# A change to a kernel

A Trainium2 kernel in raw Bass. Each change is traced through the code before it is run; then its result is given, and at the end why.

## The inputs

From the reference program:

~~~python
kernel_name = 'mk_hybrid_d2_jaxref_r8_948e2f'
~~~

The reference program's inputs, by name, type and shape:

~~~text
L0_attn_a_x: float32 [2, 1024, 128]
L0_attn_a_query_proj: float32 [16, 64, 128]
L0_attn_a_key_proj: float32 [128, 64]
L0_attn_a_value_proj: float32 [128, 64]
L0_attn_a_output_proj: float32 [128, 16, 64]
L0_attn_b_w_q: float32 [16, 64, 128]
L0_attn_b_w_k: float32 [16, 64, 128]
L0_attn_b_w_v: float32 [16, 64, 128]
L0_attn_b_w_o: float32 [128, 1024]
L0_ffn_weight: float32 [128, 128]
L0_ffn_bias: float32 [128]
L1_attn_a_Wq: float32 [128, 16, 64]
L1_attn_a_Wkv_down: float32 [128, 32]
L1_attn_a_Wk_up: float32 [32, 16, 64]
L1_attn_a_Wv_up: float32 [32, 16, 64]
L1_attn_a_Wout: float32 [16, 64, 128]
L1_attn_b_Q_w: float32 [16, 128, 64]
L1_attn_b_Q_b: float32 [16, 64]
L1_attn_b_K_w: float32 [16, 128, 64]
L1_attn_b_K_b: float32 [16, 64]
L1_attn_b_V_w: float32 [16, 128, 64]
L1_attn_b_V_b: float32 [16, 64]
L1_attn_b_O_w: float32 [16, 64, 128]
L1_attn_b_O_b: float32 [128]
L1_ffn_router: float32 [128, 8]
L1_ffn_experts_gate: float32 [8, 128, 64]
L1_ffn_experts_up: float32 [8, 128, 64]
L1_ffn_experts_down: float32 [8, 64, 128]
L1_ffn_shared_gate: float32 [128, 128]
L1_ffn_shared_up: float32 [128, 128]
L1_ffn_shared_down: float32 [128, 128]
~~~

## The kernel

This version passes the check below. Parts that the changes do not touch are left out, as marked.

~~~python
import numpy as np
import concourse.bass as bass
from concourse import mybir
from contextlib import ExitStack, contextmanager
F32 = mybir.dt.float32
F32R = mybir.dt.float32r
I32 = mybir.dt.int32
BF16 = mybir.dt.bfloat16
ALU = mybir.AluOpType
ACT = mybir.ActivationFunctionType
AX = mybir.AxisListType
B, S, D = 2, 1024, 128
# ... lines 13 to 18 left out
H, HD = 16, 64
PAIRS = H // 2
# ... lines 21 to 32 left out
QUARTERS = 4
# ... lines 34 to 36 left out
def phase(nc):
    semaphores = []
    with ExitStack() as ctx:
        def sem(name):
            semaphores.append(nc.alloc_semaphore(name=name))
# ... lines 42 to 56 left out
def setup_phase(nc, m, a, dram):
    with phase(nc) as (ctx, sem):
# ... lines 59 to 65 left out
        at, latent_weights = 2048, []
        for width in (D, LATENT, LATENT, D):
            latent_weights.append(m.scratch[0:HD, at:at + H * width].rearrange("p (h c) -> p h c", c=width))
# ... lines 69 to 192 left out
        for one in step:
            link(one(), behind=len(parts) - 1)
    link.settle()
    for one in last:
        one().then_inc(ready, 1)
def norm_phase(nc, m, tag, add, linear=False):
    with phase(nc) as (ctx, new_sem):
# ... lines 200 to 239 left out
        def _(dve):
# ... lines 241 to 257 left out
            def normalise(g):
                for t in range(g * TPG, (g + 1) * TPG):
                    last = nc.vector.tensor_scalar(xn[:, t, :], m.x[:, t, :], mv[:, t, 0:1], rstd[:, t:t + 1],
                                                   ALU.subtract, ALU.mult)
                last.then_inc(normed, 1)
            add_and_measure(y_back if add else None, 0)
            if linear:
                for g in range(0, GROUPS, 2):
                    normalise(g)
                    normalise(g + 1)
# ... lines 268 to 272 left out
            for g in range(GROUPS):
                normalise(g)
# ... lines 275 to 286 left out
    "a2": dict(q="wq_latent", k="kv_down4", v="kv_down2", o="wo_latent"),
    "a3": dict(q="wq3", k="wk3", v="wv3", o="wo3"),
}
def weights_of(a, tag):
    return a.weights[int(tag[1]) % 2]
def load_weights(sp, a, dram, tag, landed):
    w, names = weights_of(a, tag), LAYERS[tag]
    for dst, name in ((w.q, names["q"]), (w.k, names["k"]), (w.v, names["v"]), (w.o, names["o"])):
        src = dram[name][0:QUADS] if name in ("wq_latent", "wo_latent") else dram[name]
        if len(src.shape) == 3:
            sp.dma_start(dst[:, 0:src.shape[0], :], src.rearrange("n p c -> p n c")).then_inc(landed, 16)
        else:
            sp.dma_start(dst[:, 0, :], src).then_inc(landed, 16)
def attention_phase(nc, m, a, tag, dram, after, causal, biased=False, shared=False):
    with phase(nc) as (ctx, new_sem):
        def sem(name):
            return new_sem(f"{name}_{tag}")
        next_in, bias_in, bias_scaled = sem("next_in"), sem("bias_in"), sem("bias_scaled")
        cleared = sem("cleared")
        bias_mm, bias_out = sem("bias_mm"), sem("bias_out")
        small_mm, small_out = sem("small_mm"), sem("small_out")
        rounded = sem("rounded")
        chunked, maxed, max_ready = sem("chunked"), sem("maxed"), sem("max_ready")
        scored, exped, summed = sem("scored"), sem("exped"), sem("summed")
        weighed, mixed_out = sem("weighed"), sem("mixed_out")
        inverted, normed = sem("inverted"), sem("normed")
        w = weights_of(a, tag)
        score = [m.ps[:, 0:2, :], m.ps[:, 2:4, :]]
        chunk_ps, mix, small = m.ps[:, 4:6, :], m.ps[:, 6, :], m.ps[:, 7, :]
        HEADS = (slice(0, HD), slice(HD, P))
        SCALE = HD ** -0.5
        ITEMS = PAIRS * B
        QT = S // P
        steps = [(s, k) for s in range(2) for k in range((s + 1) * TPG if causal else QT)]
        NS = len(steps)
        unit_steps = [[j for j, (s, _) in enumerate(steps) if s == half] for half in range(2)]
        chunks = []
        for t in range(QT):
            keys = (t + 1) * P if causal else S
            for part, lo in enumerate(range(0, keys, BANK)):
                chunks.append((t, part, lo, min(lo + BANK, keys)))
        split_max = [any(part for t, part, _, _ in chunks if t // TPG == s) for s in range(2)]
        last_chunk = [max(c for c, (t, _, _, _) in enumerate(chunks) if t // TPG == s) for s in range(2)]
        TOTAL = ITEMS * NS
        def step(g):
            i, j = divmod(g, NS)
            s, k = steps[j]
            return i, s, k, max(0, k - s * TPG) * P if causal else 0
        def first_step(i, s):
            return i * NS + unit_steps[s][0]
        def end_step(i, s):
            return i * NS + unit_steps[s][-1] + 1
# ... lines 339 to 345 stand in the diff
        else:
            when = {("top", 0): -2, ("top", 1): 6, ("total", 0): 11, ("out", 0): 18, ("total", 1): 19, ("out", 1): 26}
            when |= {("q", 0): -15, ("q", 1): -12}
        uses = [(i * NS + at, kind, i, part) for i in range(ITEMS) for (kind, part), at in when.items()]
        if shared:
            uses += [(at, kind, b, part) for kind, b, part, at in
                     (("k", 0, 0, -20), ("k", 0, 1, -19), ("v", 0, 0, -18), ("k", 1, 0, -17), ("k", 1, 1, -16),
                      ("v", 1, 0, -14))]
        uses.sort()
        use_of = {(kind, i, part): n for n, (_, kind, i, part) in enumerate(uses)}
        uses_at = {}
        for n, (g, kind, i, part) in enumerate(uses):
            uses_at.setdefault(g, []).append((n, kind, i, part))
        FIRST = uses[0][0]
        LAST = uses[-1][0] + 1
        BEGIN = FIRST - FIRST % 2
        rounds = [(kind, i, part) for _, kind, i, part in uses if kind in "qk"]
        round_of = {one: n for n, one in enumerate(rounds)}
        def key_slot(i, ring):
            return i % B if shared else i % ring
        def value_columns(head):
            return slice(0, HD) if shared else HEADS[head]
        def sums_until(g):
            return sum(1 for x in range(min(g, TOTAL - 1) + 1) if step(x)[2] > 0)
        sums_done = []
        for g in range(TOTAL):
            sums_done.append((sums_done[-1] if sums_done else 0) + (step(g)[2] > 0))
        ring_slot = [n - 1 for n in sums_done]
        step_of_ring = [g for g in range(TOTAL) if step(g)[2] > 0]
        def probabilities(g):
            i, s, k, _ = step(g)
            return a.sums[:, unit(i, s) % 2] if k == 0 else a.p[:, ring_slot[g] % RING]
        block = ctx.enter_context(nc.Block())
        @block.sync
        def _(sp):
            if biased:
                sp.dma_start(a.qk_bias[:], dram["qk_bias"].rearrange("n p c -> p n c")).then_inc(bias_in, 16)
                for n in range(PAIRS):
                    sp.dma_start(a.v_bias[:, n, :], dram["v_bias"][n]).then_inc(bias_in, 16)
                sp.wait_ge(bias_in, (1 + PAIRS) * 16)
            if after:
                load_weights(sp, a, dram, after, next_in)
                sp.wait_ge(next_in, 4 * 16)
        @block.tensor
        def _(pe):
            def scores(g):
                i, s, k, lo = step(g)
                if g >= 2:
                    pe.wait_ge(exped, g - 1)
                if g == first_step(i, s):
                    pe.wait_ge(small_out, use_of["top", i, s] + 1)
                out, width = score[g % 2], BANK - lo
# ... lines 398 to 410 left out
            def chunk(c):
                i, (t, part, lo, hi) = c // NS, chunks[c % NS]
# ... lines 413 to 444 left out
            def use_small(n, kind, i, part):
# ... lines 446 to 457 left out
                elif kind == "top":
# ... lines 459 to 461 left out
                elif kind == "total":
# ... lines 463 to 477 left out
            for g in range(BEGIN, LAST, 2):
# ... lines 479 to 485 left out
                for use in uses_at.get(g, ()):
# ... lines 487 to 490 left out
                for use in uses_at.get(g + 1, ()):
                    use_small(*use)
        @block.scalar
        def _(act):
            def exps(g):
# ... lines 496 to 501 left out
                elif k == 0 and i > 0:
                    act.wait_ge(small_mm, use_of["total", i - 1, s] + 1)
# ... lines 504 to 511 left out
            def take_small(n, kind, i, part):
                act.wait_ge(small_mm, n + 1)
                if kind in "qk":
                    if i >= 3 and not (shared and kind == "k"):
                        act.wait_ge(scored, (i - 2) * NS)
# ... lines 517 to 527 left out
                elif kind == "v":
                    if shared:
                        last = act.activation(a.v[:, i, :, 0:HD], small.rearrange("p (t c) -> p t c", c=HD), ACT.Copy)
                    else:
                        if i >= 2:
                            act.wait_ge(weighed, (i - 1) * NS)
                        last = act.activation(a.v[:, i % 2, part * TPG:(part + 1) * TPG, :],
                                              small.rearrange("p (t c) -> p t c", c=P), ACT.Copy)
                elif kind == "top":
# ... lines 537 to 539 left out
                else:
                    if unit(i, part) >= 1:
                        act.wait_ge(inverted, QUARTERS * unit(i, part))
                    last = act.activation(a.total[:], small, ACT.Copy)
                last.then_inc(small_out, 1)
            for g in range(BEGIN, LAST, 2):
# ... lines 546 to 548 left out
                for n, kind, i, part in uses_at.get(g, ()):
# ... lines 550 to 556 left out
                for n, kind, i, part in uses_at.get(g + 1, ()):
# ... lines 558 to 560 left out
        def _(dve):
            v = nc.vector
            def row_max(c):
                i, (t, part, lo, hi) = c // NS, chunks[c % NS]
                s = t // TPG
                dve.wait_ge(chunked, c + 1)
                if split_max[s]:
                    out = a.half_max[:, part, t % TPG, :]
                    if part == 0 and t % TPG == 0 and unit(i, s) > 0:
                        dve.wait_ge(max_ready, unit(i, s))
                else:
                    out = a.neg_max[:, s, t % TPG, 0:P:HD]
                    if t % TPG == 0 and i >= 1:
                        dve.wait_ge(small_mm, use_of["top", i - 1, s] + 1)
                last = v.tensor_reduce(out, chunk_ps[:, :, 0:hi - lo], AX.X, ALU.max, negate=True)
                last.then_inc(maxed, 1)
                if c % NS == last_chunk[s]:
                    if split_max[s]:
                        if i >= 1:
                            dve.wait_ge(small_mm, use_of["top", i - 1, s] + 1)
                        dve.wait_ge(maxed, c + 1)
                        v.tensor_reduce(a.neg_max[:, s, :, 0:P:HD],
                                        a.half_max[:].rearrange("p a t h -> p t h a"), AX.X, ALU.min)\
                            .then_inc(max_ready, 1)
                    else:
                        dve.wait_ge(maxed, c + 1)
                        v.sem_inc(max_ready, 1)
            def invert(i, s, quarter):
                u, width = unit(i, s), BANK // QUARTERS
                cols = slice(quarter * width, (quarter + 1) * width)
                if quarter == 0:
                    dve.wait_ge(small_out, use_of["total", i, s] + 1)
                    if u >= 1:
                        dve.wait_ge(normed, u)
                v.reciprocal(a.inverse[:, cols], a.total[:, cols]).then_inc(inverted, 1)
            def add_out(n, i, s):
                dve.wait_ge(small_mm, n + 1)
                at = i % B * S + s * BANK
                v.tensor_tensor(m.y_t[:, at:at + BANK], m.y_t[:, at:at + BANK], small, ALU.add)\
                    .then_inc(small_out, 1)
            if biased:
                dve.wait_ge(bias_in, (1 + PAIRS) * 16)
                v.tensor_scalar(a.qk_bias[:, :, 0:1], a.qk_bias[:, :, 0:1], SCALE, None, ALU.mult)\
                    .then_inc(bias_scaled, 1)
                dve.wait_ge(bias_mm, 1)
                v.tensor_tensor(a.y_bias[:], m.o_bias[:], mix[:, 0:1], ALU.add).then_inc(bias_out, 1)
                dve.wait_ge(bias_out, 1)
            v.tensor_scalar(m.y_t[:], m.xn_t[:], 0.0, (a.y_bias if biased else m.no_bias)[:, 0:1],
                            ALU.mult, ALU.add).then_inc(cleared, 1)
            dve.wait_ge(cleared, 1)
            inverts_at = {}
            for i in range(ITEMS):
# ... lines 613 to 624 stand in the diff
        @block.gpsimd
        def _(pool):
            def round_off(n, kind, i, part):
                pool.wait_ge(small_out, n + 1)
                if i >= 2 and not (shared and kind == "k"):
                    pool.wait_ge(chunked, (i - 1) * NS)
                cols = slice(part * BANK, (part + 1) * BANK)
                if kind == "k":
                    src, dst = a.k[:, key_slot(i, 3), cols], a.k_near[:, key_slot(i, 2), cols]
                else:
                    src, dst = a.q[:, i % 3, cols], a.q_near[:, i % 2, cols]
                pool.tensor_copy(dst, src).then_inc(rounded, 1)
            def add_up(g):
                i, s, k, lo = step(g)
                pool.wait_ge(exped, g + 1)
                if k == 1:
                    pool.wait_ge(weighed, g)
                else:
                    pool.wait_ge(summed, sums_done[g] - 1)
                sums = a.sums[:, unit(i, s) % 2, :, lo:BANK]
                pool.tensor_tensor(sums, sums, probabilities(g)[:, :, lo:BANK], ALU.add).then_inc(summed, 1)
            def normalise(i, s):
                u = unit(i, s)
                pool.wait_ge(inverted, QUARTERS * (u + 1))
                pool.wait_ge(mixed_out, u + 1)
# ... lines 650 to 661 stand in the diff
def shape_constants(nc, pool, a, sem):
    blank, shaped = sem("blank"), sem("shaped")
    for buffer, value in ((a.later[:], 0.0), (a.tri_scores[:], 0.0), (a.tri_chunk[:], 0.0), (a.unit32[:], 0.0), (a.pick4_raw, 0.0)):
        pool.memset(buffer, value).then_inc(blank, 1)
    pool.wait_ge(blank, 5)
    for rows in (slice(0, HD), slice(HD, P)):
        pool.affine_select(out=a.later[rows], in_=a.later[rows], compare_op=ALU.is_ge, fill=MASKED, base=0,
                           pattern=[[-HD, 2], [1, P]], channel_multiplier=-1).then_inc(shaped, 1)
    pool.wait_ge(shaped, 2)
    for rows in QUADRANTS:
        pool.affine_select(out=a.tri_scores[rows], in_=a.tri_scores[rows], compare_op=ALU.is_ge, fill=MASKED, base=0,
                           pattern=[[LATENT, 4], [-1, P]], channel_multiplier=1).then_inc(shaped, 1)
        pool.affine_select(out=a.tri_chunk[rows], in_=a.tri_chunk[rows], compare_op=ALU.is_ge, fill=MASKED, base=0,
                           pattern=[[-LATENT, 4], [1, P]], channel_multiplier=-1).then_inc(shaped, 1)
        pool.affine_select(out=a.unit32[rows], in_=a.unit32[rows], compare_op=ALU.not_equal, fill=1.0, base=0,
                           pattern=[[-1, LATENT]], channel_multiplier=1).then_inc(shaped, 1)
        pool.affine_select(out=a.pick4_raw[rows], in_=a.pick4_raw[rows], compare_op=ALU.not_equal, fill=1.0, base=0,
                           pattern=[[0, P]], channel_multiplier=1).then_inc(shaped, 1)
    pool.wait_ge(shaped, 18)
    pool.tensor_copy(a.pick4[:], a.pick4_raw).then_inc(shaped, 1)
def stream_phase(nc, m, a, dram, after):
    with phase(nc) as (ctx, new_sem):
        def sem(name):
            return new_sem(f"{name}_stream")
        next_in = sem("next_in")
        small_mm, small_out = sem("small_mm"), sem("small_out")
        rounded = sem("rounded")
        chunked, maxed, max_ready = sem("chunked"), sem("maxed"), sem("max_ready")
        scored, exped, summed = sem("scored"), sem("exped"), sem("summed")
        weighed, mixed_out = sem("weighed"), sem("mixed_out")
        inverted, normed = sem("inverted"), sem("normed")
        norm_step, var_ready, std_ready, even_ready = (sem(n) for n in ("norm_step", "var_ready", "std_ready",
                                                                        "even_ready"))
        score = [m.ps[:, 0:2, :], m.ps[:, 2:4, :]]
        chunk_ps, mix, small = m.ps[:, 4:6, :], m.ps[:, 6, :], m.ps[:, 7, :]
        HEADS = (slice(0, HD), slice(HD, P))
        SCALE = HD ** -0.5
        QT = S // P
        layers = [dict(tag="a0", causal=False, shared=True), dict(tag="a1", causal=True, shared=False)]
        def steps_of(causal):
            return [(s, k) for s in range(2) for k in range((s + 1) * TPG if causal else QT)]
        def chunks_of(causal):
            return [(t, part, lo, min(lo + BANK, (t + 1) * P if causal else S)) for t in range(QT)
                    for part, lo in enumerate(range(0, (t + 1) * P if causal else S, BANK))]
        items, owners, all_steps, all_chunks, begins = [], [], [], [], []
        for n, layer in enumerate(layers):
            for b in range(B):
                for pair in range(PAIRS):
                    if pair == 0 or not layer["shared"]:
                        owners.append([])
                    owners[-1].append(len(items))
                    begins.append(len(all_steps))
                    all_steps += [(len(items), s, k) for s, k in steps_of(layer["causal"])]
                    all_chunks += [(len(items), *one) for one in chunks_of(layer["causal"])]
                    items.append((n, b, pair, len(owners) - 1))
        ITEMS, TOTAL = len(items), len(all_steps)
        begins.append(TOTAL)
        def layer_of(i):
            return layers[items[i][0]]
        def weights(i):
            return weights_of(a, layer_of(i)["tag"])
        def step(g):
            i, s, k = all_steps[g]
            return i, s, k, max(0, k - s * TPG) * P if layer_of(i)["causal"] else 0
        def tiles(i, s):
            return (s + 1) * TPG if layer_of(i)["causal"] else QT
        def first_step(i, s):
            return begins[i] + (tiles(i, 0) if s else 0)
        def end_step(i, s):
            return first_step(i, s) + tiles(i, s)
        def unit(i, s):
            return 2 * i + s
        def owner(i):
            return items[i][3]
        def starts_owner(i):
            return owners[owner(i)][0] == i
        def owner_done(o):
# ... lines 739 to 745 stand in the diff
                      ("q", 0): -15, ("q", 1): -12}
            if not layer_of(i)["shared"]:
                at |= {("k", 0): -16, ("k", 1): -13, ("v", 0): -8, ("v", 1): -7}
            elif starts_owner(i):
                at |= {("k", 0): -20, ("k", 1): -19, ("v", 0): -18}
            return at
        NORM_USES = {("back", 0): 2, ("back", 1): 4, ("turn", 0): 39, ("turn", 1): 41, ("line", 0): 43, ("line", 1): 45,
                     ("turn", 2): 54, ("turn", 3): 56}
        NORM_DVE = {("stats", 0): 4, ("stats", 1): 6, ("gather", 0): 8, ("invert", 0): 9, ("even", 0): 10,
                    ("even", 1): 11, ("stats", 2): 45, ("stats", 3): 47, ("gather", 1): 48, ("invert", 1): 50,
                    ("even", 2): 51, ("even", 3): 52} | {("quantise", n): 12 + n for n in range(26)}
        NORM_ACT = {("root", 0): 8, ("root", 1): 49}
        uses = [(begins[i] + at, kind, i, part) for i in range(ITEMS) for (kind, part), at in when(i).items()]
        norms = []
        for i, (n, b, pair, _) in enumerate(items):
            if n + 1 < len(layers) and pair == PAIRS - 1:
                norms.append((begins[i] + when(i)["out", 1], b))
        uses += [(start + at, kind, n, part) for n, (start, _) in enumerate(norms)
                 for (kind, part), at in NORM_USES.items()]
        uses.sort()
        use_of = {(kind, i, part): n for n, (_, kind, i, part) in enumerate(uses)}
        uses_at, dve_at, act_at = {}, {}, {}
        for n, (g, kind, i, part) in enumerate(uses):
            uses_at.setdefault(g, []).append((n, kind, i, part))
        for n, (start, _) in enumerate(norms):
            for (kind, part), at in NORM_DVE.items():
                dve_at.setdefault(start + at, []).append((kind, n, part))
            for (kind, part), at in NORM_ACT.items():
                act_at.setdefault(start + at, []).append((kind, n, part))
        FIRST, LAST = uses[0][0], uses[-1][0] + 1
        BEGIN = FIRST - FIRST % 2
        BY_VECTOR = ("out", "back", "line")
        rounds = [(kind, i, part) for _, kind, i, part in uses if kind in "qk"]
        round_of = {one: n for n, one in enumerate(rounds)}
        def value_columns(i, head):
            return slice(0, HD) if layer_of(i)["shared"] else HEADS[head]
        sums_done = []
        for g in range(TOTAL):
            sums_done.append((sums_done[-1] if sums_done else 0) + (step(g)[2] > 0))
        ring_slot = [n - 1 for n in sums_done]
        step_of_ring = [g for g in range(TOTAL) if step(g)[2] > 0]
        def probabilities(g):
            i, s, k, _ = step(g)
            return a.sums[:, unit(i, s) % 2] if k == 0 else a.p[:, ring_slot[g] % RING]
        BT = S // P
        evens = m.scratch[:, 0:S]
        even_tiles = evens.rearrange("p (t d) -> p t d", d=D)
        quant = [m.scratch[:, (1 + n) * S:(2 + n) * S] for n in range(4)]
        at = 5 * S
        scales, inverse_scales = m.scratch[:, at:at + BT * NQ], m.scratch[:, at + BT * NQ:at + 2 * BT * NQ]
        at += 2 * BT * NQ
# ... lines 797 to 807 left out
        def _(pe):
            def scores(g):
# ... lines 810 to 812 left out
                if g == first_step(i, s):
                    pe.wait_ge(small_out, use_of["top", i, s] + 1)
# ... lines 815 to 876 left out
            def use_small(n, kind, i, part):
# ... lines 878 to 883 left out
                elif kind == "top":
# ... lines 885 to 887 left out
                elif kind == "total":
# ... lines 889 to 914 left out
            for g in range(BEGIN, LAST, 2):
# ... lines 916 to 922 left out
                for use in uses_at.get(g, ()):
# ... lines 924 to 927 left out
                for use in uses_at.get(g + 1, ()):
                    use_small(*use)
        @block.scalar
        def _(act):
            def exps(g):
# ... lines 933 to 938 left out
                elif k == 0 and i > 0:
                    act.wait_ge(small_mm, use_of["total", i - 1, s] + 1)
# ... lines 941 to 948 left out
            def take_small(n, kind, i, part):
                act.wait_ge(small_mm, n + 1)
                if kind == "q":
                    if i >= 3:
                        act.wait_ge(scored, begins[i - 2])
# ... lines 954 to 967 left out
                elif kind == "top":
# ... lines 969 to 971 left out
                elif kind == "total":
                    if unit(i, part) >= 1:
                        act.wait_ge(inverted, QUARTERS * unit(i, part))
                    last = act.activation(a.total[:], small, ACT.Copy)
# ... lines 976 to 982 left out
            for g in range(BEGIN, LAST, 2):
# ... lines 984 to 986 left out
                for n, kind, i, part in uses_at.get(g, ()):
# ... lines 988 to 994 left out
                for n, kind, i, part in uses_at.get(g + 1, ()):
                    if kind not in BY_VECTOR:
                        take_small(n, kind, i, part)
                for one in (g, g + 1):
                    for _, n, part in act_at.get(one, ()):
                        root(n, part)
        @block.vector
        def _(dve):
            v = nc.vector
            link = chain(dve, norm_step)
            def row_max(c):
                i, t, part, lo, hi = all_chunks[c]
                s = t // TPG
                split = any(one[0] == i and one[2] and one[1] // TPG == s for one in all_chunks[begins[i]:begins[i + 1]])
# ... lines 1009 to 1013 left out
                else:
                    out = a.neg_max[:, s, t % TPG, 0:P:HD]
                    if t % TPG == 0 and i >= 1:
                        dve.wait_ge(small_mm, use_of["top", i - 1, s] + 1)
                last = v.tensor_reduce(out, chunk_ps[:, :, 0:hi - lo], AX.X, ALU.max, negate=True)
                last.then_inc(maxed, 1)
                ends = c + 1 == begins[i + 1] or all_chunks[c + 1][1] // TPG != s
                if ends and split:
                    if i >= 1:
                        dve.wait_ge(small_mm, use_of["top", i - 1, s] + 1)
# ... lines 1024 to 1030 left out
            def invert(i, s, quarter):
                u, width = unit(i, s), BANK // QUARTERS
                cols = slice(quarter * width, (quarter + 1) * width)
                if quarter == 0:
                    dve.wait_ge(small_out, use_of["total", i, s] + 1)
                    if u >= 1:
                        dve.wait_ge(normed, u)
                v.reciprocal(a.inverse[:, cols], a.total[:, cols]).then_inc(inverted, 1)
# ... lines 1039 to 1051 left out
            def norm_work(kind, n, part):
# ... lines 1053 to 1063 left out
                elif kind == "invert":
                    dve.wait_ge(std_ready, 2 * n + part + 1)
                    link(v.reciprocal(rstd, var))
                elif kind == "even":
                    for t in range(part % 2 * TPG, part % 2 * TPG + TPG):
                        last = v.tensor_scalar(even_tiles[:, t, :], m.x[:, base + t, :], mv[:, t, 0:1], rstd[:, t:t + 1],
                                               ALU.subtract, ALU.mult)
                    if part < 2:
                        link(last)
                    else:
                        last.then_inc(even_ready, 1)
                elif part < 24:
                    link(quantise_step(part // 2, part % 2), behind=1)
                else:
                    if part == 24:
                        link.settle()
                    quantise_step(part // 2, part % 2).then_inc(even_ready, 1)
            def quantise_step(part, half):
                columns = slice(half * BANK, (half + 1) * BANK)
                y, power, z, up = (one[:, columns] for one in quant)
                even = evens[:, columns]
                big, blocks = 1.5 * 2.0 ** 20, TPG * NQ
                scale, inverse_scale = (one[:, half * blocks:(half + 1) * blocks] for one in (scales, inverse_scales))
                def split(one):
                    return one.rearrange("p (b q) -> p b q", q=QB)
                def wide(one):
                    return one.unsqueeze(2).to_broadcast([P, blocks, QB])
                if part == 0:
                    return v.tensor_reduce(scale, split(even), AX.X, ALU.max, apply_absolute_value=True)
                if part == 1:
                    return v.tensor_scalar(scale, scale, 1.0 / FP6_MAX, 1e-30, ALU.mult, ALU.max)
                if part == 2:
                    return v.reciprocal(inverse_scale, scale)
                if part == 3:
                    return v.tensor_tensor(split(y), split(even), wide(inverse_scale), ALU.mult)
                if part == 4:
                    return v.tensor_scalar(power.bitcast(I32), y.bitcast(I32), 0x7F800000, None, ALU.bitwise_and)
                if part == 5:
                    return v.tensor_scalar(power, power, 1.0, None, ALU.max)
                if part == 6:
                    return v.scalar_tensor_tensor(z, power, big, y, ALU.mult, ALU.add)
                if part == 7:
                    return v.scalar_tensor_tensor(z, power, -big, z, ALU.mult, ALU.add)
                if part == 8:
                    return v.tensor_tensor(y, z, y, ALU.subtract)
                if part == 9:
                    return v.scalar_tensor_tensor(up, power, 1 / 16, y, ALU.mult, ALU.is_le)
                if part == 10:
                    return v.tensor_tensor(up, up, power, ALU.mult)
                if part == 11:
                    return v.scalar_tensor_tensor(z, up, -1 / 8, z, ALU.mult, ALU.add)
                return v.tensor_tensor(split(even), split(z), wide(scale), ALU.mult)
            inverts_at = {}
            for i in range(ITEMS):
# ... lines 1118 to 1124 stand in the diff
                        add_out(n, i, part)
                    elif kind in BY_VECTOR:
                        add_to_x(n, i, part)
            for g in range(BEGIN, LAST + 1):
                if g % 2 == 0:
                    take_small(g - 1)
                if 0 <= g + LEAD < TOTAL:
# ... lines 1132 to 1139 stand in the diff
        def _(pool):
            shape_constants(nc, pool, a, sem)
            def round_off(n, kind, i, part):
                pool.wait_ge(small_out, n + 1)
                cols = slice(part * BANK, (part + 1) * BANK)
                if kind == "k":
                    if owner(i) >= 2:
                        pool.wait_ge(chunked, owner_done(owner(i) - 2))
                    src, dst = a.k[:, owner(i) % 3, cols], a.k_near[:, owner(i) % 2, cols]
                else:
                    if i >= 2:
                        pool.wait_ge(chunked, begins[i - 1])
                    src, dst = a.q[:, i % 3, cols], a.q_near[:, i % 2, cols]
                pool.tensor_copy(dst, src).then_inc(rounded, 1)
            def add_up(g):
                i, s, k, lo = step(g)
                pool.wait_ge(exped, g + 1)
                if k == 1:
                    pool.wait_ge(weighed, g)
                else:
                    pool.wait_ge(summed, sums_done[g] - 1)
                sums = a.sums[:, unit(i, s) % 2, :, lo:BANK]
                pool.tensor_tensor(sums, sums, probabilities(g)[:, :, lo:BANK], ALU.add).then_inc(summed, 1)
            def normalise(i, s):
                u = unit(i, s)
                pool.wait_ge(inverted, QUARTERS * (u + 1))
                pool.wait_ge(mixed_out, u + 1)
# ... lines 1167 to 1178 stand in the diff
def latent_phase(nc, m, a, tag, dram, after):
    with phase(nc) as (ctx, new_sem):
        def sem(name):
            return new_sem(f"{name}_{tag}")
        next_in, cleared = sem("next_in"), sem("cleared")
        small_mm, small_out, rounded = sem("small_mm"), sem("small_out"), sem("rounded")
        chunked, maxed, max_ready = sem("chunked"), sem("maxed"), sem("max_ready")
        scored, exped, weighed, mixed_out = sem("scored"), sem("exped"), sem("weighed"), sem("mixed_out")
        inverted, normed = sem("inverted"), sem("normed")
        w = weights_of(a, tag)
        score, chunk_ps, mix, small = m.ps[:, 0:4, :], m.ps[:, 4:6, :], m.ps[:, 6, :], m.ps[:, 7, :]
        SCALE = HD ** -0.5
        QW = 256
        UNITS = S // QW
        ITEMS = H // 4 * B
        LEAD = 6
        SLOTS = 3
        probs = a.p[:].rearrange("p (s g) h c -> p s (g h) c", s=SLOTS)
        steps = [(s, n) for s in range(UNITS) for n in range(s + 1)]
        NS = len(steps)
        first = [steps.index((s, 0)) for s in range(UNITS)]
        chunks = []
        for s in range(UNITS):
            t, u = 2 * s, 2 * s + 1
            if s == 0:
                groups = [[(t, 0, P, 0, 0), (u, 0, 2 * P, P, 0)]]
            elif s == 1:
                groups = [[(t, 0, 3 * P, 0, 0)], [(u, 0, 4 * P, 0, 0)]]
            elif s == 2:
                groups = [[(t, 0, BANK, 0, 0)], [(u, 0, BANK, 0, 0)],
                          [(t, BANK, P, 0, 1), (u, BANK, 2 * P, P, 1)]]
            else:
                groups = [[(t, 0, BANK, 0, 0)], [(u, 0, BANK, 0, 0)], [(t, BANK, 3 * P, 0, 1)],
                          [(u, BANK, 4 * P, 0, 1)]]
            chunks += [(s, pair, group) for group in groups for pair in range(2)]
        NC = len(chunks)
        PER_STEP = NC // NS
        last_chunk = [max(c for c, one in enumerate(chunks) if one[0] == s) for s in range(UNITS)]
        split_max = [False, False, True, True]
        TOTAL, CHUNKS_IN_ALL = ITEMS * NS, ITEMS * NC
        def step(g):
            i, j = divmod(g, NS)
            return i, *steps[j]
        def tiles_of(s, n):
            return [(2 * n, 0, 0), (2 * n + 1, QW, P if n == s else 0)]
        def width(s, n):
            return QW + P if n == s else 2 * QW
        def first_step(i, s):
            return i * NS + first[s]
        def end_step(i, s):
            return i * NS + first[s] + s + 1
        def unit(i, s):
            return UNITS * i + s
        when = {("q", 0): -10, ("q", 1): -5, ("top", 0): -3, ("top", 1): -1, ("top", 2): 1, ("out", 0): 3,
                ("top", 3): 4, ("out", 1): 6, ("out", 2): 8, ("out", 3): 12}
        uses = [(i * NS + at, kind, i, part) for i in range(ITEMS) for (kind, part), at in when.items()]
# ... lines 1235 to 1240 left out
        for n, (g, kind, i, part) in enumerate(uses):
            uses_at.setdefault(g, []).append((n, kind, i, part))
# ... lines 1243 to 1254 left out
        def _(pe):
            def scores(g):
# ... lines 1257 to 1259 left out
                if n == 0:
                    pe.wait_ge(small_out, use_of["top", i, s] + 1)
# ... lines 1262 to 1271 left out
                if n == s:
                    for _, at, _ in tiles_of(s, n):
                        for quarter in range(4):
                            for head, rows in enumerate(QUADRANTS):
                                lo = at + quarter * LATENT
                                last = nc.tensor.matmul(score[:, head, lo:lo + LATENT], a.tri_scores[rows, quarter, :],
# ... lines 1278 to 1280 left out
            def chunk(c):
# ... lines 1282 to 1294 left out
                for t, lo, keys, at, _ in parts:
                    if lo + keys == (t + 1) * P:
                        for quarter in range(4):
                            for head, rows in heads:
                                lo_column = at + keys - P + quarter * LATENT
                                last = nc.tensor.matmul(chunk_ps[:, head, lo_column:lo_column + LATENT],
                                                        a.tri_chunk[rows, quarter, :], a.unit32[rows, :], start=False,
# ... lines 1302 to 1319 left out
            def use_small(n, kind, i, part):
# ... lines 1321 to 1331 left out
                elif kind == "top":
# ... lines 1333 to 1339 left out
            for g in range(FIRST, END):
# ... lines 1341 to 1345 left out
                for use in uses_at.get(g, ()):
# ... lines 1347 to 1352 left out
        def _(act):
# ... lines 1354 to 1366 left out
            def take_small(n, kind, i, part):
                act.wait_ge(small_mm, n + 1)
                if kind in "qk":
                    if kind == "q" and i >= 3:
                        act.wait_ge(scored, (i - 2) * NS)
# ... lines 1372 to 1383 left out
            for g in range(FIRST, END):
                if 0 <= g < TOTAL:
                    exps(g)
                for n, kind, i, part in uses_at.get(g, ()):
# ... lines 1388 to 1394 left out
        def _(dve):
            v = nc.vector
            def row_max(c):
# ... lines 1398 to 1400 left out
                if u >= 2 and not split_max[s] and (c % NC == 0 or chunks[c % NC - 1][0] != s):
                    dve.wait_ge(small_mm, use_of["top", (u - 2) // UNITS, (u - 2) % UNITS] + 1)
# ... lines 1403 to 1408 left out
                if c % NC == last_chunk[s]:
                    dve.wait_ge(maxed, c + 1)
                    if split_max[s]:
                        dve.wait_ge(small_mm, use_of["top", (u - 2) // UNITS, (u - 2) % UNITS] + 1)
# ... lines 1413 to 1417 left out
            def invert(i, s, half):
                u, cols = unit(i, s), slice(half * P, (half + 1) * P)
                if half == 0:
                    dve.wait_ge(mixed_out, u + 1)
                    if u >= 1:
                        dve.wait_ge(normed, u)
                v.reciprocal(a.inverse[:, cols], a.mixed_raw[:, u % 2, QW + half * P:QW + (half + 1) * P])\
                    .then_inc(inverted, 1)
# ... lines 1426 to 1433 left out
            inverts_at = {end_step(i, s) + 1: (i, s) for i in range(ITEMS) for s in range(UNITS)}
            for g in range(FIRST, END):
# ... lines 1436 to 1438 left out
                if g in inverts_at:
                    invert(*inverts_at[g], 0)
                for n, kind, i, part in uses_at.get(g, ()):
# ... lines 1442 to 1445 left out
                if g in inverts_at:
                    invert(*inverts_at[g], 1)
        @block.gpsimd
        def _(pool):
# ... lines 1450 to 1459 left out
            def normalise(i, s):
                u = unit(i, s)
                pool.wait_ge(inverted, 2 * (u + 1))
                if u >= 1:
                    pool.wait_ge(small_mm, use_of["out", (u - 1) // UNITS, (u - 1) % UNITS] + 1)
                pool.tensor_tensor(a.mixed[:, 0:QW], a.mixed_raw[:, u % 2, 0:QW], a.inverse[:, 0:QW], ALU.mult)\
                    .then_inc(normed, 1)
            norms_at = {end_step(i, s) + 1: (i, s) for i in range(ITEMS) for s in range(UNITS)}
            for g in range(FIRST, END):
                for n, kind, i, part in uses_at.get(g, ()):
                    if kind in "qk":
                        round_off(n, kind, i, part)
                if g in norms_at:
                    normalise(*norms_at[g])
# ... lines 1474 to 1645 left out
def build(nc, dram, out):
    with ExitStack() as ctx:
# ... lines 1648 to 1666 left out
        for i, one in enumerate(a.weights):
# ... lines 1668 to 1686 left out
        a.mixed, a.total, a.inverse = sb("mixed", [P, BANK]), sb("total", [P, BANK]), sb("inverse", [P, BANK])
# ... lines 1688 to 1691 left out
        def attention(tag, after=None, **how):
# ... lines 1693 to 1745 left out
~~~

## The check

Each version is built for the chip and then run in the instruction-level simulator with its race detector on. The run must end, and the outputs must be finite and agree with the reference within bounds. A version can fail by a data race, a semaphore race, a deadlock, NaN or inf, wrong values, a read of memory that it has not written, or a refusal by the build. The simulator fills memory that was never written with NaN and refuses most reads of bytes that still belong to an earlier tile.

## Change 1, to the kernel above

~~~diff
--- before.py
+++ after.py
@@ -339,7 +339,7 @@
         def unit(i, s):
             return 2 * i + s
         if causal:
-            when = {("top", 0): -6, ("top", 1): 2, ("total", 0): 7, ("out", 0): 13, ("total", 1): 15, ("out", 1): 22}
+            when = {("top", 0): -5, ("top", 1): 2, ("total", 0): 6, ("out", 0): 13, ("total", 1): 15, ("out", 1): 22}
             when |= {("q", 0): -15, ("q", 1): -12}
             if not shared:
                 when |= {("k", 0): -16, ("k", 1): -13, ("v", 0): -8, ("v", 1): -7}
@@ -613,12 +613,12 @@
                 for s in range(2):
                     at = i * NS + when["total", s] + 1
                     for quarter in range(QUARTERS):
-                        inverts_at[at + quarter] = (i, s, quarter)
+                        inverts_at.setdefault(at + quarter, []).append((i, s, quarter))
             for g in range(BEGIN, LAST + 1):
                 if 0 <= g + LEAD < TOTAL:
                     row_max(g + LEAD)
-                if g in inverts_at:
-                    invert(*inverts_at[g])
+                for one in inverts_at.get(g, ()):
+                    invert(*one)
                 for n, kind, i, part in uses_at.get(g - 1, ()):
                     if kind == "out":
                         add_out(n, i, part)
@@ -650,12 +650,15 @@
                 if u >= 1:
                     pool.wait_ge(small_mm, use_of["out", (u - 1) // 2, (u - 1) % 2] + 1)
                 pool.tensor_tensor(a.mixed[:], a.mixed_raw[:, u % 2, :], a.inverse[:], ALU.mult).then_inc(normed, 1)
-            norms_at = {i * NS + when["total", s] + QUARTERS + 1: (i, s) for i in range(ITEMS) for s in range(2)}
+            norms_at = {}
+            for i in range(ITEMS):
+                for s in range(2):
+                    norms_at.setdefault(i * NS + when["total", s] + QUARTERS + 1, []).append((i, s))
             for g in range(BEGIN, LAST + 1):
                 if 0 <= g - 1 < TOTAL and step(g - 1)[2] > 0:
                     add_up(g - 1)
-                if g in norms_at:
-                    normalise(*norms_at[g])
+                for one in norms_at.get(g, ()):
+                    normalise(*one)
                 for n, kind, i, part in uses_at.get(g, ()):
                     if kind in "qk":
                         round_off(n, kind, i, part)
@@ -739,7 +742,7 @@
             return begins[owners[o][-1] + 1]
         def when(i):
             if layer_of(i)["causal"]:
-                at = {("top", 0): -6, ("top", 1): 2, ("total", 0): 7, ("out", 0): 13, ("total", 1): 15, ("out", 1): 22,
+                at = {("top", 0): -5, ("top", 1): 2, ("total", 0): 6, ("out", 0): 13, ("total", 1): 15, ("out", 1): 22,
                       ("q", 0): -15, ("q", 1): -12}
             else:
                 at = {("top", 0): -2, ("top", 1): 6, ("total", 0): 11, ("out", 0): 18, ("total", 1): 19, ("out", 1): 26,
@@ -1118,7 +1121,7 @@
                 for s in range(2):
                     at = begins[i] + when(i)["total", s] + 1
                     for quarter in range(QUARTERS):
-                        inverts_at[at + quarter] = (i, s, quarter)
+                        inverts_at.setdefault(at + quarter, []).append((i, s, quarter))
             def take_small(g):
                 for n, kind, i, part in uses_at.get(g, ()):
                     if kind == "out":
@@ -1132,8 +1135,8 @@
                     row_max(g + LEAD)
                 if g % 2 == 1:
                     take_small(g - 1)
-                if g in inverts_at:
-                    invert(*inverts_at[g])
+                for one in inverts_at.get(g, ()):
+                    invert(*one)
                 for work in dve_at.get(g, ()):
                     norm_work(*work)
         @block.gpsimd
@@ -1167,12 +1170,15 @@
                 if u >= 1:
                     pool.wait_ge(small_mm, use_of["out", (u - 1) // 2, (u - 1) % 2] + 1)
                 pool.tensor_tensor(a.mixed[:], a.mixed_raw[:, u % 2, :], a.inverse[:], ALU.mult).then_inc(normed, 1)
-            norms_at = {begins[i] + when(i)["total", s] + QUARTERS + 1: (i, s) for i in range(ITEMS) for s in range(2)}
+            norms_at = {}
+            for i in range(ITEMS):
+                for s in range(2):
+                    norms_at.setdefault(begins[i] + when(i)["total", s] + QUARTERS + 1, []).append((i, s))
             for g in range(BEGIN, LAST + 1):
                 if 0 <= g - 1 < TOTAL and step(g - 1)[2] > 0:
                     add_up(g - 1)
-                if g in norms_at:
-                    normalise(*norms_at[g])
+                for one in norms_at.get(g, ()):
+                    normalise(*one)
                 for n, kind, i, part in uses_at.get(g, ()):
                     if kind in "qk":
                         round_off(n, kind, i, part)
~~~

### Trace

**Step 1. The hunks, in order.**
- Hunk 1, `attention_phase`, causal `when`: `("top", 0)` goes from -6 to -5 and `("total", 0)` from 7 to 6. This touches `small` (PSUM bank 7), `a.neg_max`, `a.total`, `small_mm` and `small_out`.
- Hunk 2, DVE: `inverts_at` holds lists. This touches `a.total`, `a.inverse`, `inverted`.
- Hunk 3, Pool: `norms_at` holds lists. This touches `a.mixed`, `a.mixed_raw`, `normed`.
- Hunk 4, `stream_phase`: the same two moves in causal `when(i)`.
- Hunks 5 and 6, stream DVE: lists for `inverts_at`.
- Hunk 7, stream Pool: lists for `norms_at`.

No operand, shape or buffer is new.

**Step 2. Slots of the causal schedule.** TPG = 4, QT = 8 and NS = 4 + 8 = 12. Modulo 12 the old slots are top0 6, top1 2, total0 7, out0 1, total1 3, out1 10, q 9 and 0, k 8 and 11, v 4 and 5. The new slots exchange 6 and 7. Item i's total0 is at 12i+6 and item i+1's top0 at 12i+7, still one use per slot. `use_of`, `uses_at` and `sort` derive from the same table, so every index of `small_mm` and `small_out` follows the exchange.

**Step 3. Do two inverts share a slot, and in which order?** total0 of item i inverts at 12i+7 to 12i+10. total1 of item i-1, at 12i+3, inverts at 12i+4 to 12i+7. At 12i+7 both (i-1,1,quarter 3) and (i,0,quarter 0) fall. A plain dict would have lost the first, but `setdefault(...).append` keeps both. The loop visits i-1, s=1 before i, s=0, so quarter 3 comes first. For i=1 the list at 19 is (0,1,3), (1,0,0). For i=0 slot 7 holds one entry. After the last item nothing follows total1. Unit order is preserved.

**Step 4. Can ACT overwrite `a.total` early?** `act.wait_ge(inverted, QUARTERS * unit(i, part))` for i=1, part 0 needs 8, which quarter 3 of (0,1) supplies. All four reads are then complete. The overwrite is closed.

**Step 5. Can that wait hang?** ACT reaches total(1,0) in pair 18, in the first half. The eighth increment comes from DVE at g=19, after `row_max(19 + LEAD)`, which needs `chunked` at 20 + LEAD. The PE's second-half use loop is last in its pair, so the chunk for g=19, if issued within its pair, precedes the use that waits for ACT's `small_out`. The exact chunk position is in left-out lines. The PE's `scores(19)` waits `exped` >= 18, meaning steps 0 to 17, issued on ACT in earlier pairs. No printed cycle appears.

**Step 6. DVE waiting for Pool.** At g=19 `invert(1,0,0)` waits `normed` >= 2, and Pool normalises (0,1) at 15+5 = 20. Pool first runs `add_up(19)`, which needs `exped` >= 20. That needs ACT's exps of step 19 in pair 18. ACT is held by total(1,0) only until quarter 3, which DVE issued before the blocking invert. Exps of step 19 needs scores 19 and top(1,1) at 14, whose row maxima precede DVE's g=19. Pool's normalise then needs `inverted` >= 8 (already issued), `mixed_out` >= 2 (unit 1 ends at step 12) and out(0,0) at 13. The order of the lists is what saves this: the reverse would have DVE wait for `small_out` with quarter 3 unissued. The stall ends.

**Step 7. `a.inverse` and `a.mixed`.** Quarter 0 of unit 2 overwrites `a.inverse` after `normed` >= 2, so Pool has read unit 1's inverse. The other quarters follow it on DVE, whose queue is strict FIFO per the Trainium skill's TensorE page. Norm slots are 12i+11 and 12i+20, that is 11 and 8 modulo 12: no sharing, in unit order. out0 at 12i+13 still lies after 12i+11.

**Step 8. Is the sum ready for the earlier total?** Unit (i,0) has steps 12i to 12i+3. The last add is at Pool g=12i+4, before 12i+6. Pool does not wait for total there. The PE's own wait on `summed` is in left-out lines. If it is derived from the end step it is unaffected. Exps of the next item waits on `small_mm` of `use_of["total", i - 1, s]`, now met earlier.

**Step 9. The later top.** `scores` at step 12i waits `small_out` of top(i,0), now at 12i-5 and still five steps ahead. `row_max` for item i+1 s=0 waits `small_mm` of the same use; DVE comes there at 12i+12-LEAD. A cycle would need LEAD of about 18 or more, while the table asks only about 9 (chunk 3 ready by -6 before). LEAD's value is left out, but the printed steps give room. A later top relaxes the need for `max_ready`.

**Step 10. Stream, the change of layer.** Item 15 begins at 240 and item 16 at 256. top(16,0) is now at 251, together with total(15,0). The tuple sort puts "top" before "total". Top needs item 16's chunk 259, with DVE at 259-LEAD, around 250. That is no later than before relative to the use. total(15,0) needs `inverted` >= 120, reached at DVE 247. Total1 of item 15 at 259 inverts at 260 to 263. Total0 of item 16 at 262 inverts at 263 to 266. The list at 263 is (15,1,3), (16,0,0). Norms are at 264 and 267. All are in unit order.

**Step 11. Stream, DVE takes and norm work.** On odd g DVE runs `take_small(g - 1)` before the inverts. Could a vector use at total's slot sit behind total? Norm start 266 gives back 268, 270, line 309, 311, turn 305, 307, 320, 322. Total0 slots are 262+12j, including 310 and 322. At 322 "total" sorts before "turn", which ACT takes. No "out", "back" or "line" stands behind a total. At 311, "line" sorts before "top", and DVE takes it at 312. DVE's g=311 wait ends through Pool 312 without needing it.

**Step 12. Root on ACT.** At g=275 DVE runs (16,1,3), (17,0,0), then the norm `invert`, which waits `std_ready`. Root is at ACT's pair 274 end, after total(17,0) at 274 and top(18,0) at 275. Both are satisfiable: quarter 3 precedes, and top's chunk 283 is reduced by DVE g=275 with LEAD at least 8. Root 1 at 315 and invert at 316 meet no moved use.

**Step 13. PSUM bank 7.** Total and top swap order, both evacuated by ACT. `add_out` waits `small_mm` n+1 and raises `small_out`. No new pair of engines meets in the bank from the moved uses. The PE's wait before each use is left out but indexed by n.

**Step 14. Weighing.** The riskiest new access is the write of `a.total` for (i,0), now one slot before DVE's last reciprocal of (i-1,1). It is closed by `act.wait_ge(inverted, QUARTERS * unit(i, part))` together with the list's order. The remaining risk is a cycle through left-out PE or ACT lines. The forecast is a pass.

Verdict before the run: it passes the check (chance of passing: 89 in 100).

### Result

The version passed the check. It also gave the right result on a Trainium2 chip.

## Why change 1 passed

A near version deadlocked:

~~~text
DeadlockException: Deadlock detected!
simulate(): machine quiescent with 6 timeline(s) still parked — deadlock:
  Core 0: ACT waits for DVE, DVE waits for ACT.
  Core 0: ACT is stuck at I-9310 (Activation, kernel.py:975): inverted_stream (Sem112) is 127 and must be >= 128. DVE I-11624 (Reciprocal, kernel.py:1038) would add 1, but comes 1 instruction after I-11623, where DVE is stuck; 112 more instructions would add to it.
  Core 0: DVE is stuck at I-11623 (EventSemaphore, just before kernel.py:1038): small_out_stream (Sem102) is 155 and must be >= 156. ACT I-9310 (Activation, kernel.py:975) would add 1, but ACT is stuck at it; 186 more instructions would add to it.
[cut]
~~~

From that version to this one (the hunks that bear on the fault; 2 others are left out):

~~~diff
--- before.py
+++ after.py
@@ -614,10 +614,10 @@
                     at = i * NS + when["total", s] + 1
                     for quarter in range(QUARTERS):
-                        inverts_at[at + quarter] = (i, s, quarter)
+                        inverts_at.setdefault(at + quarter, []).append((i, s, quarter))
             for g in range(BEGIN, LAST + 1):
                 if 0 <= g + LEAD < TOTAL:
                     row_max(g + LEAD)
-                if g in inverts_at:
-                    invert(*inverts_at[g])
+                for one in inverts_at.get(g, ()):
+                    invert(*one)
                 for n, kind, i, part in uses_at.get(g - 1, ()):
                     if kind == "out":
@@ -1119,5 +1122,5 @@
                     at = begins[i] + when(i)["total", s] + 1
                     for quarter in range(QUARTERS):
-                        inverts_at[at + quarter] = (i, s, quarter)
+                        inverts_at.setdefault(at + quarter, []).append((i, s, quarter))
             def take_small(g):
                 for n, kind, i, part in uses_at.get(g, ()):
@@ -1133,6 +1136,6 @@
                 if g % 2 == 1:
                     take_small(g - 1)
-                if g in inverts_at:
-                    invert(*inverts_at[g])
+                for one in inverts_at.get(g, ()):
+                    invert(*one)
                 for work in dve_at.get(g, ()):
                     norm_work(*work)
~~~

The tightest place is DVE's slot at the change of layer. `("total", 0): 6` puts the total of (16,0) at 256+6 = 262, so its first reciprocal is due at 263. Item 15 is not causal: its second total is at 240+19 = 259, so its quarters run from 260 to 263. Both claim 263.

`inverts_at.setdefault(at + quarter, []).append((i, s, quarter))` keeps both, and `for one in inverts_at.get(g, ()):` runs the older unit first.

The near version wrote `inverts_at[at + quarter] = (i, s, quarter)`, so (16,0,0) replaced (15,1,3). ACT, about to write `a.total` for unit 32, waits for 4·32 = 128 increments. The message shows `inverted_stream` at 127, one quarter short. DVE stands in front of the reciprocal of the next unit, waiting for `small_out_stream` 156; it is at 155, and the next increment is that ACT instruction's own. With the list, quarter 3 goes out before DVE's wait, so ACT reaches 128.

The deciding rule comes from the code: one reciprocal per quarter must be issued before ACT's count. The old `("total", 0): 7` protected the plain dict, since its first quarter fell at 264. In `attention_phase` the same collision falls at 12i+7 for i from 1; the near version stopped in the stream, so its failure there is not run. The `norms_at` lists hold one entry per slot (264 and 267 here).

The trace in hindsight. The forecast was right. Step 3 decided it, with steps 6 and 10: it found the shared slot 12i+7, said a plain dict "would have lost the first", and step 10 recounted the list at 263 as (15,1,3), (16,0,0). The near version's 127 against 128 is that lost quarter. Steps 5, 8 and 13 rested on left-out PE lines, and steps 9, 10 and 12 on a guessed LEAD; the pass settles that no cycle arises there, and the chip run gave the right result too.

To carry over. When a schedule kept in a dict keyed by step has an entry moved, recount the keys across neighbouring items and at the change of layer for two works on one key. Where they meet, check that both survive, and that the one another engine's count needs is issued before the one that waits on that engine.
